# A change to a kernel

A Trainium2 kernel in raw Bass. Each change is traced through the code before it is run; then its result is given, and at the end why.

## The inputs

The reference program's inputs, by name, type and shape:

~~~text
x: float32 [4, 512, 128]
ctx_1024: float32 [4, 32, 128]
mask_BxSxS2_bf1: bool [4, 512, 32]
mask_BxS2_bf1: bool [4, 32]
mask_BxS2_ff1: float32 [4, 32]
L0_xattn_qkv_w: float32 [384, 128]
L0_xattn_qkv_b: float32 [384]
L0_xattn_sa_out_w: float32 [128, 128]
L0_xattn_sa_out_b: float32 [128]
L0_xattn_in_proj_w: float32 [384, 128]
L0_xattn_in_proj_b: float32 [384]
L0_xattn_mha_out_w: float32 [128, 128]
L0_xattn_mha_out_b: float32 [128]
L0_xattn_lin1_w: float32 [512, 128]
L0_xattn_lin1_b: float32 [512]
L0_xattn_lin2_w: float32 [128, 512]
L0_xattn_lin2_b: float32 [128]
L0_xattn_ln1_g: float32 [128]
L0_xattn_ln1_b: float32 [128]
L0_xattn_ln2_g: float32 [128]
L0_xattn_ln2_b: float32 [128]
L0_xattn_ln3_g: float32 [128]
L0_xattn_ln3_b: float32 [128]
L0_ffn_w_switch: float32 [128, 8]
L0_ffn_b_switch: float32 [8]
L0_ffn_w1: float32 [8, 128, 512]
L0_ffn_b1: float32 [8, 512]
L0_ffn_w2: float32 [8, 512, 128]
L0_ffn_b2: float32 [8, 128]
L1_xattn_Wq: float32 [128, 128]
L1_xattn_Wkv: float32 [128, 256]
L1_xattn_Wo: float32 [128, 128]
L1_ffn_slot_query: float32 [1, 16, 128]
L1_ffn_d_Wq: float32 [128, 128]
L1_ffn_d_Wk: float32 [128, 128]
L1_ffn_d_Wv: float32 [128, 128]
L1_ffn_d_Wo: float32 [128, 128]
L1_ffn_d_bq: float32 [128]
L1_ffn_d_bk: float32 [128]
L1_ffn_d_bv: float32 [128]
L1_ffn_d_bo: float32 [128]
L1_ffn_c_Wq: float32 [128, 128]
L1_ffn_c_Wk: float32 [128, 128]
L1_ffn_c_Wv: float32 [128, 128]
L1_ffn_c_Wo: float32 [128, 128]
L1_ffn_c_bq: float32 [128]
L1_ffn_c_bk: float32 [128]
L1_ffn_c_bv: float32 [128]
L1_ffn_c_bo: float32 [128]
L1_ffn_e_ln_g: float32 [16, 128]
L1_ffn_e_ln_b: float32 [16, 128]
L1_ffn_e_W1: float32 [16, 128, 512]
L1_ffn_e_b1: float32 [16, 512]
L1_ffn_e_Wg: float32 [16, 128, 512]
L1_ffn_e_bg: float32 [16, 512]
L1_ffn_e_W2: float32 [16, 512, 128]
L1_ffn_e_b2: float32 [16, 128]
L2_xattn_Wq: float32 [64, 128]
L2_xattn_Wk: float32 [64, 128]
L2_xattn_Wv: float32 [64, 128]
L2_xattn_Wout: float32 [128, 64]
L2_ffn_w_g: float32 [128, 8]
L2_ffn_c_fc: float32 [8, 128, 512]
L2_ffn_c_proj: float32 [8, 512, 128]
L3_xattn_wq: float32 [128, 128]
L3_xattn_bq: float32 [128]
L3_xattn_wk: float32 [128, 128]
L3_xattn_bk: float32 [128]
L3_xattn_wv: float32 [128, 128]
L3_xattn_bv: float32 [128]
L3_xattn_wo: float32 [128, 128]
L3_xattn_bo: float32 [128]
L3_ffn_router_w: float32 [8, 128]
L3_ffn_w1: float32 [8, 128, 256]
L3_ffn_b1: float32 [8, 256]
L3_ffn_w2: float32 [8, 256, 128]
L3_ffn_b2: float32 [8, 128]
~~~

## The kernel

This version passes the check below. Parts that the changes do not touch are left out, as marked.

~~~python
from contextlib import ExitStack
import numpy as np
import concourse.bass as bass
from concourse import mybir
ALU = mybir.AluOpType
ACT = mybir.ActivationFunctionType
AX = mybir.AxisListType
F32 = mybir.dt.float32
BF16 = mybir.dt.bfloat16
F32R = mybir.dt.float32r
U8 = mybir.dt.uint8
U32 = mybir.dt.uint32
P = 128
B = 4
S = 512
D = 128
NK = 32
C = S // P
E = 8
SE = 16
SLOTS = 16
# ... lines 22 to 27 left out
ATT = {
# ... lines 29 to 55 left out
SEQ0 = [("stats", None, "x"), ("scale", "xn"), ("fuse",), ("turn", "xn", D, None, None), ("keys",), ("out", "L0so"),
# ... lines 57 to 60 left out
        ("stats", "out", "r"), ("scale", "x3"), ("gain",), ("stats", "x3", "x"), ("scale", "xn"),
        ("turn", "xn", D, None, None), ("router", "wr0"),
        ("count", "m0"), ("invert",)]
SEQ1 = [("stats", "m0", "x", "only"), ("turn", "x", D, None, None), *folded("L1"),
        ("stats", "out2", "x"), ("scale", "xn"), ("turn", "xn", D, None, "CB"), ("project", "Dk"), ("values",),
# ... lines 66 to 73 stand in the diff
LEAD = 6
BUSY_TURN = (4, 5, 5, 4)
NORM_X3 = 4
X3_SCALE = [q for q in SEQ0 if q[0] == "scale"].index(("scale", "x3"))
# ... lines 78 to 86 left out
ALL_TURNS = [q[1] for q in SEQ0 + SEQ1 + SEQ2 + SEQ3 if q[0] == "turn"]
MIX_TURN = {q[3:]: i for i, q in enumerate(ALL_TURNS) if q.startswith("mix")}
def tiles_of(k):
    return BY_TOKEN[ALL_TURNS[k][3:]] if ALL_TURNS[k].startswith("mix") else tuple(range(B))
def told(k):
# ... lines 92 to 108 stand in the diff
           ("L2q", 128), ("L2k", 64), ("L2v", 64),
           ("L3q", 128), ("L3k", 128), ("L3v", 128), ("L3o", 128),
           ("Dq", 128), ("Dk", 128), ("Dv", 128), ("Do", 128),
           ("CBq", 128), ("CBk", 128), ("CBv", 128), ("CBo", 128),
           ("wr0", 8), ("wr2", 8), ("wr3", 8)]
# ... lines 114 to 143 left out
SQ_AT, SQ_N = places(SQUARES)
# ... lines 145 to 178 left out
def build(nc, ins, out):
    ctx = ExitStack()
    with ctx:
        def sb(name, shape, dt=F32):
            return ctx.enter_context(nc.sbuf_tensor(name, shape, dt))
        def under(name, shape, dt=F32R):
# ... lines 185 to 191 left out
        xs = r_[:, :].rearrange("p (a d) -> p a d", d=D + 1)
# ... lines 193 to 195 left out
        xT = sb("xT", [P, B, S])
# ... lines 197 to 204 left out
        wout2 = sb("wout2", [64, D])
# ... lines 206 to 233 left out
        for n in ("L0", "CB"):
            a = ATT[n]
            KB[n] = by_b(kv[:, 0:B * a["R"]])
            KR[n] = by_b(kr[:, 0:B * a["R"]])
# ... lines 238 to 245 stand in the diff
        rz = sb("rz", [P, S])
# ... lines 247 to 254 left out
        kts = sb("kts", [P, B * NK])
        rep = sb("rep", [P, B, P])
        vr = sb("vr", [P, B, D])
# ... lines 258 to 264 stand in the diff
        kf_t = xT[:, 0, 0:2 * B * NK]
        madd_t = sb("madd_t", [P, B, C, NK])
        madd2 = sb("madd2", [P, B, NK])
        m3c = sb("m3c", [P, B])
        m3r = sb("m3r", [P, B, NK], F32R)
        row0_r = sb("row0_r", [P, 1], F32R)
        neg = sb("neg", [P, NEG_N], F32R)
        lg = sb("lg", [P, B * C, E])
# ... lines 273 to 276 left out
        oh = sb("oh", [P, 2 * B * C, E], BF16)
        tri = sb("tri", [P, P], BF16)
        ones = sb("ones", [P, P], BF16)
        negmean = sb("negmean", [P, B * C])
# ... lines 281 to 301 left out
        pair = rep[:, 0:2, :].rearrange("p a (h s) -> p (a h) s", s=SLOTS)
# ... lines 303 to 326 left out
        tok_d = {"m2": nc.dram_tensor("tok2", (E * CAP2, D + 1), F32, kind="Internal").ap()}
        res_d = {"m0": nc.dram_tensor("res0", (B * S, D), F32, kind="Internal").ap(),
                 "m2": nc.dram_tensor("res2", (2 * B * S, D), F32, kind="Internal").ap()}
        ps = [ctx.enter_context(nc.psum_tensor(f"ps{i}", [P, 512], F32)) for i in range(8)]
# ... lines 331 to 356 left out
        var_ready, rstd_ready = tile_sems("var_ready"), tile_sems("rstd_ready")
# ... lines 358 to 361 left out
        out_mm = sem("out_mm")
# ... lines 363 to 367 left out
        f_mm, f_sb, f_exp = sem("f_mm"), sem("f_sb"), sem("f_exp")
# ... lines 369 to 372 left out
        centred = sem("centred")
        dq_mm, qblk_ready, dv_mm, dv_sb, da_mm, att_ready = (
            sem(n) for n in ("dq_mm", "qblk_ready", "dv_mm", "dv_sb", "da_mm", "att_ready"))
        dmax, dnorm, dp_mm, dp_sb = (tile_sems(n) for n in ("dmax", "dnorm", "dp_mm", "dp_sb"))
        nm_ready, tok_act = sem("nm_ready"), sem("tok_act")
# ... lines 378 to 382 left out
        def W(name):
            return sq[:, slice(*SQ_AT[name])]
# ... lines 385 to 389 left out
        def K(name):
            return con[:, slice(*CON_AT[name])]
        ident = K("ident")
        def bc(ap, shape, axes):
            for i in axes:
                ap = ap.unsqueeze(i)
            return ap.to_broadcast(shape)
        units0 = {"m0": 0, "whole": 4 * E, "m2": 4 * E + C * (B - 1)}
        done0 = {"m0": 0, "whole": E, "m2": E + B - 1}
        cols = lambda c: slice(P * c, P * c + P)
        KV = {"L0": 0, "CB": 1, "L3": 2}
        vf_t = {"L1": rep[:, :, :].rearrange("p b (c h k) -> p b c h k", c=2, h=2),
# ... lines 402 to 419 left out
        for a in PLACED.values():
# ... lines 421 to 424 left out
            a["gb"] = a["nb"] * a["eg"]
# ... lines 426 to 431 stand in the diff
            return big[:, 2:4, t, :].rearrange("p g (c n) -> p g c n", c=C)[:, :, c, :]
# ... lines 433 to 447 left out
        def _(sp):
# ... lines 449 to 455 left out
            sp.dma_start(wout2[:, :], ins["wout2"]).then_inc(ld_w2, 16)
# ... lines 457 to 465 left out
            sp.dma_start(mask2[:, :, :], ins["mask2"].to_broadcast([P, B * NK]).rearrange("p (b k) -> p b k", b=B)).then_inc(ld_s, 16)
            sp.dma_start(mask3[:, :, :], ins["mask3"].to_broadcast([P, B * NK]).rearrange("p (b k) -> p b k", b=B)).then_inc(ld_s, 16)
# ... lines 468 to 529 left out
        def _(pe):
            mm = nc.tensor.matmul
            n = dict(turn=0, proj=0, smax=0, att=0, blk=0, g=0, h=0, normed=0, after_average=0, mix=0, raw=0)
# ... lines 533 to 539 stand in the diff
                mixes = src.startswith("mix")
                n["raw"] += src == "x"
                tok, raw_k = told(k), n["raw"]
                normed = None if n["after_average"] or mixes or src == "x" else n["normed"] - 1
                n["after_average"] = 0
                def stage(t):
# ... lines 546 to 553 left out
                    if normed is not None:
                        pe.wait_ge(tok_act, 4 * normed + t + 1)
# ... lines 556 to 562 left out
                        last = nc.tensor.transpose(ps[2 * t + (src == "xs")][:, cols(c)], from_, ident)
                    last.then_inc(turned, 1)
                return stage
            def project(name):
# ... lines 567 to 570 left out
                def stage(t):
                    pe.wait_ge(xT_ready, turns(k, t))
                    mm(ps[2 * t + 1][0:width, :], w, xT[:, t, :], start=True, stop=True).then_inc(proj_mm, 1)
# ... lines 574 to 590 left out
            def up(f):
                k, blk = n["turn"] - 1, n["blk"]
                n["blk"] += 1
                def stage(t):
                    if f == 0:
                        pe.wait_ge(xT_ready, turns(k, t))
                        pe.wait_ge(ld_w2, 32)
                    if f >= 2:
                        pe.wait_ge(blk_sb[t], blk - 1)
                    mm(ps[2 * t + 1 - f % 2][:, :], W("L0l1")[:, cols(f)], xT[:, t, :], start=True, stop=True).then_inc(blk_mm[t], 1)
# ... lines 601 to 603 left out
                def stage(t):
                    pe.wait_ge(blk_sb[t], blk)
                    for c in range(C):
                        for f in range(4):
                            last = mm(ps[2 * t + 1][:, cols(c)], big[:, f, t, cols(c)], W("L0l2")[:, cols(f)], start=f == 0, stop=f == 3)
                    last.then_inc(out_mm, 1)
# ... lines 610 to 636 left out
                def stage(t):
                    pe.wait_ge(s_max[t], smax)
                    for c in range(C):
                        last = nc.tensor.transpose(ps[2 * t][0:H, cols(c)], mx[:, C * t + c, 0:H], ident)
                    last.then_inc(m_turned, 1)
                n["att"] += 1
                return stage
            def prob(name, g0):
                a = ATT[name]
                RB, H, PD, m = (a[i] for i in ("RB", "H", "PD", "at_once"))
# ... lines 647 to 649 left out
                def stage(t):
# ... lines 651 to 656 left out
                    for g in range(g0, g0 + m):
                        mine = slice(rows * g, rows * (g + 1))
# ... lines 659 to 663 left out
            def mix(name):
# ... lines 665 to 670 left out
                mine = lambda j: K(name + "_of")[:, 32 * j % (hb * dh):32 * j % (hb * dh) + 32]
                def stage(t):
# ... lines 673 to 688 left out
                                  start=True, stop=True)
# ... lines 690 to 700 stand in the diff
                    last.then_inc(s_mm[t], 1)
# ... lines 702 to 704 left out
            def fout(name):
                k = n["turn"] - 1
                def stage(t):
                    pe.wait_ge(xT_ready, turns(k, t))
                    for i in range(ATT[name]["H"]):
                        for j in range(2):
                            half_ = slice(64 * j, 64 * j + 64)
                            w = VF[name].shape[2]
                            last = mm(ps[2 * t + j][:, w * i:w * (i + 1)], big[half_, 0, t, 256 + P * i:256 + P * (i + 1)], VF[name][half_, t, :],
                                      start=True, stop=True)
                    last.then_inc(out_mm, 1)
# ... lines 716 to 726 stand in the diff
                return stage
            def values():
                k = n["turn"] - 1
                def stage(t):
                    pe.wait_ge(xT_ready, turns(k, t))
                    for c in range(C):
                        last = mm(ps[2 * t][:, cols(c)], xT[:, t, cols(c)], W("Dv"), start=True, stop=True)
                    last.then_inc(dv_mm, 1)
                return stage
            def dscore(g):
# ... lines 737 to 746 left out
            def dturn():
                def stage(t):
                    for g in range(2):
                        pe.wait_ge(dnorm[t], g + 1)
                        for c in range(C):
                            last = nc.tensor.transpose(ps[2 * t + 1 - g][:, cols(c)], big[:, g, t, cols(c)], ident)
                        last.then_inc(dp_mm[t], 1)
                return stage
            def daverage():
                def stage(t):
                    pe.wait_ge(dp_sb[t], 2)
                    o = ps[2 * t][:, 0:2 * P]
                    for c in range(C):
                        last = mm(o, r[:, C * t + c, :], probs_T(t, c), start=c == 0, stop=c == C - 1)
                    last.then_inc(da_mm, 1)
# ... lines 762 to 764 left out
            def count(name):
# ... lines 766 to 788 left out
            def fuse():
                def stage(t):
                    if t == 0:
                        pe.wait_ge(ld_vo, 16)
                        pe.wait_ge(ld_c, 32)
                        mm(ps[7][:, 0:D], W("L0v"), W("L0so"), start=True, stop=True)
                        mm(ps[7][:, D:2 * D], V("L0bv").to_broadcast([P, P]), W("L0so"), start=True, stop=True).then_inc(fuse_mm, 1)
                return stage
            def keys():
                def stage(t):
                    if t == 0:
                        pe.wait_ge(ld_w, 16)
                        pe.wait_ge(fused, 2)
                        prepare("L0", keys_in)
                return stage
            def sum_fetched():
                def stage(t):
                    pe.wait_ge(back[t], 16 * 2)
                    for c in range(C):
                        for q in range(2):
                            last = mm(ps[2 * t][:, cols(c)], diagonal(B * C * q + C * t + c), yg[:, t, q, c, :], start=q == 0, stop=q == 1)
                    last.then_inc(out_mm, 1)
                return stage
            make = dict(sum=sum_fetched, turn=turn, project=project, fuse=fuse, keys=keys, out=out_tokens, up=up, down=down, score=score, maxima=maxima, prob=prob,
                        mix=mix, fscore=fscore, fsoft=fsoft, fout=fout, router=router, values=values, dscore=dscore, dturn=dturn,
                        daverage=daverage, count=count, invert=invert, scale=scale)
            def prepare(name, keys):
# ... lines 816 to 820 left out
                mm(ps[kb_][0:a["PD"], 0:B * a["nk"]], W(name + "k"), keys, start=True, stop=True).then_inc(k_mm, 1)
# ... lines 822 to 831 left out
            def fold_weights():
                for i, (w, m) in enumerate((("L1k", P), ("L1v", P), ("L2k", 64), ("L2v", 64))):
                    last = mm(ps[0][0:m, cols(i)], W(w), keys_in, start=True, stop=True)
                last.then_inc(f_mm, 1)
                pe.wait_ge(f_sb, 1)
                pe.wait_ge(centred, 1)
                low, high = slice(0, 64), slice(64, P)
                mm(ps[1][:, cols(0)], W("L1q")[low, :], kf_t[low, cols(0)], start=True, stop=True)
                mm(ps[5][:, cols(0)], W("L1q")[high, :], kf_t[high, cols(0)], start=True, stop=True)
                mm(ps[1][:, cols(1)], W("L2q")[low, :], kf_t[low, cols(1)], start=True, stop=True)
                mm(ps[5][:, P:P + E], rz[:, 0:P], W("wr2"), start=True, stop=True).then_inc(f_mm, 1)
            def fold_values():
# ... lines 844 to 850 stand in the diff
                for c in range(nb):
                    mm(ps[1][:, 0:(nb + 1) * E], ones[:, :], bc(oh[:, c, :], [P, nb + 1, E], [1]), start=c == 0, stop=False)
# ... lines 853 to 928 left out
                        last = nc.tensor.transpose(ps[b // 4][:, cols(b % 4)], xg[:, g % 2, b * (D + 1):b * (D + 1) + D] if name == "m2" else xg0[:, g * gb + b, :], ident)
# ... lines 930 to 1047 left out
            def slot_experts():
# ... lines 1049 to 1051 left out
                mm(ps[0][:, 0:D], attT[:, :], W("Do"), start=True, stop=True).then_inc(slot_mm, 1)
# ... lines 1053 to 1089 left out
            wavefront(make, SEQ0)
            placed("m0", 0, ld_m0, [])
            pe.wait_ge(gy_st[1], stores("m0", PLACED["m0"]["n"] // 2))
# ... lines 1093 to 1099 stand in the diff
            wavefront(make, SEQ3)
            mixture(w3, 256, ld_m3, b2_blocks)
        @block.scalar
        def _(act):
            A = nc.scalar.activation
            n = dict(turn=0, proj=0, blk=0, h=0, moe=0, norm=0, scale=0, smax=0)
            def turn(src, width, affine, fold):
                k = n["turn"]
                n["turn"] += 1
                def stage(t):
# ... lines 1110 to 1112 left out
                    if affine:
                        A(xT[:, t, :], ps[2 * t][:, :], ACT.Identity, bias=V("b" + affine), scale=V("g" + affine)).then_inc(xT_ready, 1)
                    elif src == "soft":
                        A(big[:, 0, t, 256:256 + P * width], ps[2 * t][:, 0:P * width], ACT.Identity).then_inc(xT_ready, 1)
                    elif src == "xs":
                        A(xT[:, t, :], ps[2 * t + 1][:, :], ACT.Identity).then_inc(xT_ready, 1)
                        A(qTR[:, t, :], ps[2 * t + 1][:, :], ACT.Identity).then_inc(x_high, 1)
                    else:
                        A(xT[:, t, :], ps[2 * t][:, :], ACT.Identity).then_inc(xT_ready, 1)
# ... lines 1122 to 1128 left out
                def stage(t):
                    act.wait_ge(proj_mm, 4 * k + t + 1)
                    A(qT[:, t, :], ps[2 * t + 1][:, :], ACT.Identity, bias=V(bias) if bias else 0.0).then_inc(proj_ready, 1)
                    if name in ("L0q", "CBq", "L3q"):
                        A(qR[:, t, :], ps[2 * t + 1][:, :], ACT.Identity,
                          bias=V(bias) if bias else 0.0).then_inc(qR_ready, 1)
# ... lines 1135 to 1147 left out
                return stage
            def fsoft(name):
# ... lines 1150 to 1156 stand in the diff
                        last = A(mine, mine, ACT.Exp, scale=rstd[:, c:c + 1])
                    last.then_inc(f_exp, 1)
                return stage
            def counted(name, u=None):
                n["smax"] += 1
            def up(f):
                blk = n["blk"]
                n["blk"] += 1
                def stage(t):
                    act.wait_ge(blk_mm[t], blk + 1)
                    A(big[:, f, t, :], ps[2 * t + 1 - f % 2][:, :], ACT.Relu, bias=V("L0bl1", f)).then_inc(blk_sb[t], 1)
                return stage
            def dscore(g):
                blk = n["blk"]
                n["blk"] += 1
                def stage(t):
                    act.wait_ge(dmax[t], g + 1)
                    A(big[:, g, t, :], ps[2 * t + 1 - g][:, :], ACT.Exp, bias=dm[:, t, g:g + 1],
                      scale=ATT["CB"]["scale"], accum_out=dsum[:, t, g:g + 1]).then_inc(blk_sb[t], 1)
                return stage
            def dturn():
                def stage(t):
                    for g in range(2):
                        act.wait_ge(dp_mm[t], g + 1)
                        A(big[:, 2 + g, t, :], ps[2 * t + 1 - g][:, :], ACT.Identity).then_inc(dp_sb[t], 1)
                return stage
            def stats(added, dst, raw=None):
                n["norm"] += 1
                return None
            def scale(where):
                k, norm = n["scale"], n["norm"]
# ... lines 1188 to 1190 left out
                def stage(t):
                    act.wait_ge(nm_ready, 4 * k + t + 1)
                    for c in range(C * t + (C - ACT_SHARE if where == "xn" else 0), C * t + C):
                        last = A(dst[:, c, 0:D], src[:, c, :], ACT.Identity, bias=negmean[:, c:c + 1], scale=rstd[:, c:c + 1])
                    last.then_inc(tok_act, 1)
                return stage
            def router(name):
# ... lines 1198 to 1207 left out
            def keys():
                def stage(t):
                    if t == B - 1:
                        round_keys("L0")
# ... lines 1212 to 1251 left out
                def stage(t):
                    for f in range(2):
                        mix_unit(0, t, f)
# ... lines 1255 to 1278 left out
            A(eu, uu, ACT.Silu).then_inc(e_silu, 1)
# ... lines 1280 to 1286 stand in the diff
            whole_expert(ACT.Gelu, (B - 1,))
            wavefront(make, SEQ3)
# ... lines 1289 to 1291 left out
        def _(dve):
# ... lines 1293 to 1295 left out
            def link(i):
                n["chain"] += 1
                i.then_inc(dve_chain, 1)
                dve.wait_ge(dve_chain, n["chain"])
            def chunks(t):
                return slice(C * t, C * t + C)
            def stats(added, dst, raw=None):
                n["norm"] += 1
                n["raw"] += bool(raw)
                fold, out_k, raw_k = n["fold"], n["out"], n["raw"]
# ... lines 1306 to 1308 left out
                def stage(t):
                    tt = chunks(t)
                    def summed(i):
                        if not raw:
                            link(i)
                            return
                        i.then_inc(sum_ready, 1)
                        dve.wait_ge(sum_ready, 4 * raw_k + t - 3)
                    if fold:
                        dve.wait_ge(res_ready, 4 * (fold - 1) + t + 1)
                    if added == "out":
                        dve.wait_ge(out_mm, 4 * out_k + t + 1)
# ... lines 1321 to 1325 left out
                    elif added == "out2":
                        dve.wait_ge(out_mm, 4 * out_k + t + 1)
                        for j in range(2):
                            mine = slice(C * t + 2 * j, C * t + 2 * j + 2)
# ... lines 1330 to 1336 left out
                    elif added == "m2":
                        dve.wait_ge(out_mm, 4 * out_k + t + 1)
# ... lines 1339 to 1348 left out
                    i.then_inc(var_ready[t], 1)
                return stage
            def scale(where):
                k = n["norm"]
                src = r if where == "xn" and k in (2, 3) else x
                dst = {"xn": xn}.get(where)
# ... lines 1355 to 1361 stand in the diff
                    i.then_inc(tok_ready, 1)
                return stage
            def turn(src, width, affine, fold):
# ... lines 1365 to 1367 left out
            def score(name, u):
                a = ATT[name]
                R, H, cpu = (a[i] for i in ("R", "H", "cpu"))
                n["smax"] += 1
                smax = n["smax"]
                def stage(t):
                    dve.wait_ge(s_mm[t], smax)
                    c0 = C * t + u * cpu
                    src = ps[2 * t + u % 2][:, 0:cpu * R].rearrange("p (c h k) -> p c h k", c=cpu, h=H)
                    v.tensor_reduce(mx[:, c0:c0 + cpu, 0:H], src, AX.X, ALU.max).then_inc(s_max[t], 1)
                return stage
            def maxima(name):
                H, att = ATT[name]["H"], n["att"]
                n["att"] += 1
                def stage(t):
                    dve.wait_ge(m_turned, 4 * att + t + 1)
                    v.tensor_copy(mT[0:H, t, :], ps[2 * t][0:H, :]).then_inc(mT_ready, 1)
                return stage
            def fscore(name):
                n["smax"] += 1
# ... lines 1388 to 1394 stand in the diff
                    link(v.tensor_reduce(top, soft(name, t), AX.X, ALU.max))
                    v.tensor_tensor(soft(name, t), soft(name, t), bc(top, [P, C, H, NK], [3]), ALU.subtract).then_inc(s_max[t], 1)
                return stage
            def fsoft(name):
                f, H = n["soft"], ATT[name]["H"]
                n["soft"] += 1
                def stage(t):
                    dve.wait_ge(f_exp, 4 * f + t + 1)
                    total = rs[:, chunks(t), 0:H]
                    link(v.tensor_reduce(total, soft(name, t), AX.X, ALU.add))
                    link(v.reciprocal(total, total))
                    v.tensor_tensor(soft(name, t), soft(name, t), bc(total, [P, C, H, NK], [3]), ALU.mult).then_inc(tok_ready, 1)
                return stage
            def mix(name):
# ... lines 1409 to 1411 left out
                G, hb, dh, H = (ATT[name][i] for i in ("G", "hb", "dh", "H"))
                turn_k = told(MIX_TURN[name])
                def by_token(t):
                    if name == "L0":
                        dve.wait_ge(res_ready, 4 * (fold - 1) + t + 1)
                    for j in range(2):
                        dve.wait_ge((z_mm, av_mm)[j], 4 * k + t + 1)
                        mine = slice(C * t + 2 * j, C * t + 2 * j + 2)
                        both = ps[2 * t + j][:, 0:2 * G * (hb * dh + hb)].rearrange("p (a n) -> p a n", a=2 * G)
# ... lines 1421 to 1426 left out
                def stage(t):
# ... lines 1428 to 1434 left out
                    dve.wait_ge(av_mm, 4 * att + t + 1)
# ... lines 1436 to 1441 stand in the diff
                    dve.wait_ge(lg_mm, 4 * k + t + 1)
                    s_ = ps[2 * t + 1][:, 0:C * E].rearrange("p (c e) -> p c e", e=E)
# ... lines 1444 to 1454 stand in the diff
                    dve.wait_ge(dv_mm, t + 1)
                    v.tensor_copy(r[:, chunks(t), :], ps[2 * t][:, :].rearrange("p (c d) -> p c d", c=C)).then_inc(dv_sb, 1)
                return stage
            def dscore(g):
                blk = dblk0 + g
                def stage(t):
                    dve.wait_ge(blk_mm[t], blk + 1)
                    link(v.tensor_reduce(dm[:, t, g:g + 1], ps[2 * t + 1 - g][:, :], AX.X, ALU.max))
                    v.tensor_scalar(dm[:, t, g:g + 1], dm[:, t, g:g + 1], -ATT["CB"]["scale"], None, ALU.mult).then_inc(dmax[t], 1)
                return stage
            dblk0 = sum(banks_used(q) for q in SEQ0 + SEQ1)
            def normed():
                def stage(t):
                    for g in range(2):
                        dve.wait_ge(blk_sb[t], dblk0 + g + 1)
                        link(v.reciprocal(drs[:, t, g:g + 1], dsum[:, t, g:g + 1]))
                        v.tensor_scalar(big[:, g, t, :], big[:, g, t, :], drs[:, t, g:g + 1], None, ALU.mult).then_inc(dnorm[t], 1)
                return stage
            def daverage():
# ... lines 1474 to 1483 left out
            def first_largest(src, dst, kk):
                m = kk.stop - kk.start
                link(v.tensor_reduce(gm[:, kk], src, AX.X, ALU.max))
                link(v.tensor_tensor(gt[:, kk, :], src, bc(gm[:, kk], [P, m, E], [2]), ALU.is_equal))
                link(v.tensor_tensor(gt[:, kk, :], gt[:, kk, :], bc(K("first"), [P, m, E], [1]), ALU.mult))
                link(v.tensor_reduce(gs[:, kk], gt[:, kk, :], AX.X, ALU.max))
                v.tensor_tensor(dst, gt[:, kk, :], bc(gs[:, kk], [P, m, E], [2]), ALU.is_equal).then_inc(oh_ready, 1)
# ... lines 1491 to 1499 left out
            def count(name):
                k = 0 if name == "m0" else 1
                def stage(t):
                    dve.wait_ge(cum_mm, 4 * k + t + 1)
                    counted = ps[2 * t][:, 0:C * E].rearrange("p (c e) -> p c e", e=E)
# ... lines 1505 to 1522 left out
            def prepared(name):
# ... lines 1524 to 1536 left out
                RB, PD = a["RB"], a["PD"]
# ... lines 1538 to 1544 left out
            def fuse():
                def stage(t):
                    if t == 0:
                        dve.wait_ge(fuse_mm, 1)
                        v.tensor_tensor(W("L0v"), ps[7][:, 0:D], ident, ALU.add).then_inc(fused, 1)
                        dve.wait_ge(ld_r0, 16)
                        v.tensor_tensor(ROW("so_b"), ROW("so_b"), ps[7][:, D:2 * D], ALU.add).then_inc(fused, 1)
                return stage
            def keys():
                def stage(t):
                    if t == 0:
                        dve.wait_ge(ld_r, 32)
                        prepared("L0")
                return stage
            def heads():
# ... lines 1560 to 1567 left out
            def up(f):
                if f != 1:
                    return None
                def stage(t):
                    if t == 0:
                        dve.wait_ge(ld_w2, 32)
                        at = SQ_AT["L1q"][0]
                        both = sq[:, at:at + 2 * (SQ_AT["L2q"][0] - at)].rearrange("p (i n) -> p i n", i=2)[:, :, 0:D]
                        v.tensor_scalar(rz[:, 0:P], ident, -1.0 / D, None, ALU.add)
                        link(v.tensor_reduce(gm[:, 0:2], both, AX.X, ALU.add))
                        link(v.tensor_scalar(gm[:, 0:2], gm[:, 0:2], 1.0 / D, None, ALU.mult))
# ... lines 1579 to 1585 stand in the diff
                part = lambda i, m: ps[0][0:m, cols(i)].rearrange("p (b k) -> p b k", b=B)
                v.tensor_copy(kf_t[:, cols(0)], ps[0][:, cols(0)])
                v.tensor_copy(kf_t[0:64, cols(1)], ps[0][0:64, cols(2)])
                for c in range(2):
                    v.tensor_tensor(vf_t["L1"][:, :, c, :, :], bc(part(1, P), [P, B, 2, NK], [2]),
                                    bc(K("L1_dim"), [P, B, 2, NK], [1, 3]), ALU.mult)
                v.tensor_copy(vf_t["L2"], bc(part(3, 64), [64, B, C, NK], [2])).then_inc(f_sb, 1)
            def folded_keys():
                dve.wait_ge(f_mm, 2)
                for h in range(2):
# ... lines 1596 to 1608 stand in the diff
                dve.wait_ge(dq_mm, 1)
                link(v.tensor_scalar(dqT[:, :], ps[2][:, 0:SLOTS], V("Dbq"), None, ALU.add))
                v.tensor_tensor(qblk[:, :, :], bc(dqT[:, :], [P, SE, SLOTS], [1]), bc(K("CB_dim"), [P, SE, SLOTS], [2]),
# ... lines 1612 to 1630 left out
            def whole_low_of(t):
# ... lines 1632 to 1634 left out
                v.tensor_tensor(whole_low[:, t % 2, :], xT[:, t, :], qTR[:, t, :].bitcast(F32), ALU.subtract).then_inc(low_ready, 1)
            def whole_out(t):
                dve.wait_ge(gy_mm, done0["last"] + 1 if t == B - 1 else done0["whole"] + t + 1)
                v.tensor_copy(whole_y[:, chunks(t), :], ps[6 + t % 2][:, :].rearrange("p (c d) -> p c d", c=C)).then_inc(gy_sb, 1)
# ... lines 1639 to 1750 left out
            dve.wait_ge(slot_mm, 5)
# ... lines 1752 to 1762 stand in the diff
            whole_low_of(0)
# ... lines 1764 to 1815 left out
        def _(pool):
            g_ = nc.gpsimd
# ... lines 1818 to 1820 left out
            def link(i):
                n["chain"] += 1
                i.then_inc(pool_chain, 1)
                pool.wait_ge(pool_chain, n["chain"])
            def rstd_of(rows, t, width, done):
                tt = slice(C * t, C * t + width)
                link(g_.tensor_scalar(rstd[0:rows, tt], mv[0:rows, tt, 1], EPS, None, ALU.add))
                g_.tensor_tensor(rstd[0:rows, tt], rstd[0:rows, tt], half[0:rows, 0:width], ALU.pow).then_inc(done, 1)
            def stats(added, dst, raw=None):
                n["norm"] += 1
                k = n["norm"]
                def stage(t):
                    pool.wait_ge(var_ready[t], k)
# ... lines 1834 to 1847 stand in the diff
                n["turn"] += 1
                normed = n["scale"] - 1
                if not fold:
                    return None
                def stage(t):
                    pool.wait_ge(tok_ready, 4 * k + t + 1)
                    pool.wait_ge(tok_act, 4 * normed + t + 1)
                    tt = slice(C * t, C * t + C)
# ... lines 1856 to 1869 left out
            def up(f):
# ... lines 1871 to 1874 left out
                def stage(t):
                    tt = slice(C * t, C * t + C)
                    g_.tensor_tensor(x[:, tt, :], x[:, tt, :], bc(ROW("b3"), [P, C, D], [1]), ALU.add).then_inc(b3_in, 1)
                return stage
            def maxima(name):
                if name not in ("CB", "L3"):
                    return None
                mix, w, width, loaded = ("m2", moe_w, 512, ld_m2) if name == "CB" else ("m3", w3, 256, ld_m3)
                def stage(t):
                    if t == 0:
                        pool.wait_ge(loaded, 32 * E)
                    if name == "L3" or t < 2:
                        for e in (2 * t, 2 * t + 1):
                            split_expert(mix, w, width, e)
# ... lines 1889 to 1897 left out
            def router(name):
# ... lines 1899 to 1901 left out
                def stage(t):
                    pool.wait_ge(x_high, B + t + 1)
                    g_.tensor_tensor(xnR[:, t, :], xT[:, t, :], qTR[:, t, :].bitcast(F32), ALU.subtract).then_inc(x_low, 1)
                return stage
            def count(name):
                def stage(t):
                    pool.wait_ge(oh_ready, t + 1)
                    tt = slice(C * t, C * t + C)
                    g_.tensor_tensor(named[:, tt, :, :], bc(oh[:, tt, :], [P, C, 2, E], [2]),
                                     bc(K("pair")[:, 2 * C * t:2 * C * t + 2 * C].rearrange("p (c j) -> p c j", j=2), [P, C, 2, E], [3]),
                                     ALU.mult).then_inc(named_ready, 1)
# ... lines 1913 to 1931 left out
                def stage(t):
                    if t == 0:
                        pool.wait_ge(cleared, 48)
                    pool.wait_ge(idx_ready, 4 * k + t + 1)
                    pool.wait_ge(tok_act, 4 * xs_scaled + t + 1)
                    for c in range(C * t, C * t + C):
                        send(name, c)
# ... lines 1939 to 1955 left out
            def values_by_heads(name):
# ... lines 1957 to 1971 left out
                g_.tensor_copy(VZ[name][:, :, :, a["hb"] * dh:], bc(sel, [P, nz, G, a["hb"]], [1, 1])).then_inc(kv_ready, 1)
# ... lines 1973 to 1975 left out
            def heads():
                fold = residual.pop()
                def stage(t):
                    if t == 0:
                        values_by_heads("L0")
                    fold(t)
# ... lines 1982 to 1984 left out
            def keys():
                def stage(t):
                    if t == 0:
                        keys_by_heads("L0")
                return stage
            make = dict(keys=keys, heads=heads, project=project, count=count, stats=stats, scale=scale, turn=turn, up=up, maxima=maxima, fscore=fscore, router=router)
# ... lines 1991 to 2000 left out
            g_.memset(zero[:, D:D + 1], SKIP).then_inc(zeroed, 1)
            g_.memset(attT[:, :], 0.0).then_inc(zeroed, 1)
            g_.memset(half[:, :], -0.5).then_inc(minus_half, 1)
# ... lines 2004 to 2011 left out
            g_.memset(hTm[:, :], 0.0).then_inc(slot_zero, 1)
# ... lines 2013 to 2015 left out
            g_.memset(uTm[:, :, :], 0.0).then_inc(slot_zero, 1)
            pool.wait_ge(slot_rows, 6)
            repeat("CB", oT[:, :, :])
# ... lines 2019 to 2025 stand in the diff
            pool.wait_ge(sent, SENT)
            by_heads("L3")
            deliver("m2", 1)
            wavefront(make, SEQ3)
# ... lines 2030 to 2094 left out
~~~

## The check

Each version is built for the chip and then run in the instruction-level simulator with its race detector on. The run must end, and the outputs must be finite and agree with the reference within bounds. A version can fail by a data race, a semaphore race, a deadlock, NaN or inf, wrong values, a read of memory that it has not written, or a refusal by the build. The simulator fills memory that was never written with NaN and refuses most reads of bytes that still belong to an earlier tile.

## Change 1, to the kernel above

~~~diff
--- before.py
+++ after.py
@@ -66,8 +66,8 @@
         ("dscore", 0), ("dscore", 1), ("dnorm",), ("dturn",), ("daverage",)]
 SEQ2 = [*attention("CB"), ("out", "CBo"),
         ("stats", "out", "x", "only"), ("turn", "x", D, None, None), *folded("L2"),
-        ("stats", "out2", "x", "also"), ("turn", "x", D, None, None), ("router", "wr2"), ("count", "m2"), ("place", "m2"), ("turn", "xs", D, None, None)]
-CHOICE = SEQ2.index(("router", "wr2"))
+        ("choose",), ("stats", "out2", "x", "also"), ("router", "wr2"), ("count", "m2"), ("turn", "xs", D, None, None)]
+CHOICE = SEQ2.index(("choose",))
 SEQ3 = [("sum",), ("stats", "m2", "x"), ("scale", "xn"), ("turn", "xn", D, None, "L3"), ("project", "L3q"), *attention("L3"),
         ("out", "L3o"), ("stats", "out", "x"), ("scale", "xn"), ("turn", "xn", D, None, None), ("router", "wr3"), ("gap",), ("first",)]
 AHEAD = 2 * B
@@ -92,17 +92,18 @@
     return sum(q not in ("x", "xs") for q in ALL_TURNS[:k])
 def turns(k, t):
     return sum(len(tiles_of(i)) for i in range(k)) + sum(i <= t for i in tiles_of(k))
-def wavefront(make, seq, late=None, rising=None):
-    stages = [make[name](*how) if name in make else None for name, *how in seq]
+def staged(make, seq):
+    return [make[name](*how) if name in make else None for name, *how in seq]
+def skewed(stages, seq, late=None):
     for step in range(len(stages) + B - 1):
         order = list(reversed(range(B)))
         if late and 0 <= step - B + 1 < len(seq) and seq[step - B + 1][0] == late:
             order = order[1:] + order[:1]
-        if rising and step >= rising:
-            order = list(range(B))
         for t in order:
             if 0 <= step - t < len(stages) and stages[step - t]:
                 stages[step - t](t)
+def wavefront(make, seq, late=None):
+    skewed(staged(make, seq), seq, late)
 SQUARES = [("L0v", 128), ("L0so", 128), ("L0q", 128), ("L0k", 128), ("L0mv", 128), ("L0o", 128),
            ("L0l1", 512), ("L0l2", 512),
            ("L1q", 128), ("L1k", 128), ("L1v", 128), ("L1o", 128),
@@ -238,8 +239,9 @@
             VZ[n] = kv[:, NL0:NL0 + B * (D + a["H"])].rearrange("p (b g n) -> p b g n", b=B, g=a["G"])
             VZ_AT[n] = lambda t: t
         KR["L3"] = kvR
-        KF = {n: sb("kf_" + n, [P, B, ATT[n]["R"]]) for n in ("L1", "L2")}
-        VF = {"L1": sb("vf_L1", [P, B, D]), "L2": sb("vf_L2", [P, B, 2 * D])}
+        KF = {"L1": sb("kf_L1", [P, B, ATT["L1"]["R"]]), "L2": sb("kf_L2", [P, B, NK + E])}
+        VF = {"L1": sb("vf_L1", [P, B, D]), "L2": sb("vf_L2", [P, B, 2 * D + 2 * E])}
+        vf_turned = xT[:, 1, :]
         n3 = len(BY_TOKEN["L3"])
         VZ["L3"] = VF["L1"][:, :, :].rearrange("p a b -> p (a b)")[:, 0:n3 * (D + 16)].rearrange("p (b g n) -> p b g n", b=n3, g=4)
         VZ_AT["L3"] = BY_TOKEN["L3"].index
@@ -258,7 +260,7 @@
         st = sb("st", [P, B * C, 6])
         mv = sb("mv", [P, B * C, 2])
         rstd = sb("rstd", [P, B * C])
-        half = sb("half", [P, C])
+        half = sb("half", [P, 2 * C])
         early = sb("early", [P, 1])
         mx = sb("mx", [P, B * C, 16])
         rs = sb("rs", [P, B * C, 16])
@@ -426,6 +428,9 @@
             a["pieces"] = 1 if a["cap"] <= 512 else 2
             a["N"] = a["cap"] // a["pieces"]
         done0["last"] = done0["m2"] + PLACED["m2"]["n"] * PLACED["m2"]["nb"]
+        PAIRED = sum(q[0] == "stats" for q in SEQ0 + SEQ1 + SEQ2)
+        def rstds(t, k):
+            return k - (t == 2 and k >= PAIRED)
         def soft(name, t):
             return big[:, 0, t, 0:C * ATT[name]["R"]].rearrange("p (c h k) -> p c h k", c=C, h=ATT[name]["H"])
         def probs_T(t, c):
@@ -533,7 +538,7 @@
             source = {"xn": xn, "xs": xs, "x": x}
             wq = {"L0q": W("L0q"), "Dk": W("Dk"), "CBq": W("CBq"), "L3q": W("L3q")}
             wout = {"L0so": W("L0v"), "L0o": W("L0o"), "CBo": W("CBo"), "L3o": W("L3o")}
-            wr = {k: W(k) for k in ("wr0", "wr2", "wr3")}
+            wr = {k: W(k) for k in ("wr0", "wr3")}
             def turn(src, width, affine, fold):
                 k = n["turn"]
                 n["turn"] += 1
@@ -690,11 +695,11 @@
                     last.then_inc(av_mm, 1)
                 return stage
             def fscore(name):
-                k, R = n["turn"] - 1, ATT[name]["R"]
+                k, R = n["turn"] - 1, KF[name].shape[2]
                 n["smax"] += 1
                 def stage(t):
                     pe.wait_ge(xT_ready, turns(k, t))
-                    pe.wait_ge(f_sb, 3)
+                    pe.wait_ge(f_sb, 5)
                     for q in range(C):
                         c = chunk_at(name, q)
                         last = mm(ps[2 * t + 1][:, R * q:R * (q + 1)], xT[:, t, cols(c)], KF[name][:, t, :], start=True, stop=True)
@@ -716,11 +721,11 @@
                 return stage
             def router(name):
                 k = n["turn"] - 1
-                n["normed"] += name == "wr2"
+                if name == "wr2":
+                    n["normed"] += 1
+                    return None
                 def stage(t):
                     pe.wait_ge(xT_ready, turns(k, t))
-                    if name == "wr2" and t == 0:
-                        pe.wait_ge(centred, 2)
                     for c in range(C):
                         last = mm(ps[2 * t + 1][:, c * E:(c + 1) * E], xT[:, t, cols(c)], wr[name], start=True, stop=True)
                     last.then_inc(lg_mm, 1)
@@ -844,7 +849,12 @@
                 for b in range(B):
                     mm(ps[3][:, cols(b)], vf_t["L1"][:, b, :, :, :].rearrange("p c h k -> p (c h k)"), W("L1o"), start=True, stop=True)
                 for b in range(B):
-                    last = mm(ps[4][:, cols(b)], vf_t["L2"][:, b, :, :].rearrange("p c k -> p (c k)"), wout2[:, :], start=True, stop=True)
+                    mm(ps[4][:, cols(b)], vf_t["L2"][:, b, :, :].rearrange("p c k -> p (c k)"), wout2[:, :], start=True, stop=True)
+                mm(ps[5][:, :], wout2[:, :], vf_t["L2"].rearrange("p b c k -> p (b c k)"), start=True, stop=True).then_inc(f_mm, 1)
+                pe.wait_ge(centred, 2)
+                pe.wait_ge(f_sb, 3)
+                for b in range(B):
+                    last = mm(ps[1][:, E * b:E * b + E], vf_turned[:, cols(b)], W("wr2"), start=True, stop=True)
                 last.then_inc(f_mm, 1)
             def count_second():
                 nb = B * C
@@ -1093,7 +1103,12 @@
             keep_busy(ps[2], BUSY - 4)
             wavefront(make, SEQ1)
             slot_experts()
-            wavefront(make, SEQ2, None, CHOICE)
+            stages = staged(make, SEQ2)
+            skewed(stages[:CHOICE], SEQ2)
+            *_, counted, rows_turned = stages
+            for t in range(B):
+                counted(t)
+                rows_turned(t)
             placed("m2", 1, ld_m2, ["L3"])
             whole_expert(ld_m2, True)
             keep_busy(ps[2], BUSY_RETURN)
@@ -1150,7 +1165,7 @@
                 smax, norm, R = n["smax"], n["norm"], ATT[name]["R"]
                 def stage(t):
                     act.wait_ge(s_max[t], smax)
-                    act.wait_ge(rstd_ready[t], norm)
+                    act.wait_ge(rstd_ready[t], rstds(t, norm))
                     for q in range(C):
                         c = C * t + chunk_at(name, q)
                         mine = big[:, 0, t, R * q:R * (q + 1)]
@@ -1280,7 +1295,16 @@
             act.wait_ge(e_h, 2)
             A(eg, gg, ACT.Silu).then_inc(e_silu, 1)
             round_keys("CB")
-            wavefront(make, SEQ2, None, CHOICE)
+            stages = staged(make, SEQ2)
+            skewed(stages[:CHOICE], SEQ2)
+            *_, scaled, _, rows_turned = stages
+            for t in range(2):
+                scaled(t)
+                rows_turned(t)
+            for t in range(2, B):
+                scaled(t)
+            for t in range(2, B):
+                rows_turned(t)
             chances()
             whole_expert(ACT.Gelu, range(B - 1))
             placed("m2", 1, ACT.Gelu, None)
@@ -1355,7 +1379,7 @@
                 if where == "x3":
                     return None
                 def stage(t):
-                    dve.wait_ge(rstd_ready[t], k)
+                    dve.wait_ge(rstd_ready[t], rstds(t, k))
                     for c in range(C - ACT_SHARE):
                         i = v.tensor_scalar(dst[:, C * t + c, 0:D], src[:, C * t + c, :], mv[:, C * t + c, 0:1],
                                             rstd[:, C * t + c:C * t + c + 1], ALU.subtract, ALU.mult)
@@ -1388,7 +1412,12 @@
                 smax, H = n["smax"], ATT[name]["H"]
                 def stage(t):
                     dve.wait_ge(s_mm[t], smax)
-                    s_ = ps[2 * t + 1][:, 0:C * ATT[name]["R"]].rearrange("p (c h k) -> p c h k", c=C, h=H)
+                    if name == "L1":
+                        s_ = ps[2 * t + 1][:, 0:C * ATT[name]["R"]].rearrange("p (c h k) -> p c h k", c=C, h=H)
+                    else:
+                        both = ps[2 * t + 1][:, 0:C * (NK + E)].rearrange("p (c n) -> p c n", c=C)
+                        s_ = both[:, :, 0:NK].unsqueeze(2)
+                        v.tensor_copy(lg[:, chunks(t), :], both[:, :, NK:])
                     mask = bc(madd_t[:, t, :, :], [P, C, H, NK], [2]) if name == "L1" else bc(madd2[:, t, :], [P, C, H, NK], [1, 1])
                     top = mx[:, chunks(t), 0:H]
                     link(v.tensor_tensor(soft(name, t), s_, mask, ALU.add))
@@ -1436,6 +1465,8 @@
                     v.tensor_tensor(xT[:, t, :], ps[2 * t][:, :], rz[:, :], ALU.mult).then_inc(tok_ready, 1)
                 return stage
             def router(name):
+                if name == "wr2":
+                    return None
                 k = n["lg"]
                 n["lg"] += 1
                 def stage(t):
@@ -1444,11 +1475,18 @@
                     if name == "wr0":
                         link(v.tensor_tensor(lg[:, chunks(t), :], s_, bc(ROW("sw_b"), [P, C, E], [1]), ALU.add))
                         first_largest(lg[:, chunks(t), :], oh[:, chunks(t), :], chunks(t))
-                    elif name == "wr3":
+                    else:
                         v.tensor_copy(lg[:, chunks(t), :], s_).then_inc(lg_read, 1)
-                    else:
-                        link(v.tensor_copy(lg[:, chunks(t), :], s_))
-                        first_largest(lg[:, chunks(t), :], oh[:, chunks(t), :], chunks(t))
+                return stage
+            def choose():
+                out_k = n["out"]
+                def stage(t):
+                    dve.wait_ge(out_mm, 4 * out_k + t + 1)
+                    for j in range(2):
+                        mine = slice(C * t + 2 * j, C * t + 2 * j + 2)
+                        i = v.tensor_tensor(lg[:, mine, :], lg[:, mine, :], ps[2 * t + j][:, 2 * D:2 * D + 2 * E].rearrange("p (c e) -> p c e", c=2), ALU.add)
+                    link(i)
+                    first_largest(lg[:, chunks(t), :], oh[:, chunks(t), :], chunks(t))
                 return stage
             def values():
                 def stage(t):
@@ -1579,7 +1617,7 @@
                         v.tensor_tensor(both, both, bc(gm[:, 0:2], [P, 2, D], [2]), ALU.subtract).then_inc(centred, 1)
                 return stage
             make = dict(count=count, stats=stats, scale=scale, turn=turn, score=score, maxima=maxima, fscore=fscore, fsoft=fsoft, router=router,
-                        up=up, values=values, dscore=dscore, dnorm=normed, daverage=daverage, mix=mix, fuse=fuse, keys=keys, heads=heads)
+                        up=up, values=values, dscore=dscore, dnorm=normed, daverage=daverage, mix=mix, fuse=fuse, keys=keys, heads=heads, choose=choose)
             def fold_keys():
                 dve.wait_ge(f_mm, 1)
                 dve.wait_ge(kv_ready, 1)
@@ -1596,13 +1634,20 @@
                     v.tensor_scalar(KF["L1"][:, :, NK * h:NK * h + NK], ps[1 + 4 * h][:, cols(0)].rearrange("p (b k) -> p b k", b=B),
                                     ATT["L1"]["scale"], None, ALU.mult)
                 v.tensor_copy(W("wr2"), ps[5][:, P:P + E]).then_inc(centred, 1)
-                v.tensor_scalar(KF["L2"][:, :, :], ps[1][:, cols(1)].rearrange("p (b k) -> p b k", b=B),
+                v.tensor_copy(KF["L2"][:, :, NK:], bc(ps[5][:, P:P + E], [P, B, E], [1]))
+                v.tensor_scalar(KF["L2"][:, :, 0:NK], ps[1][:, cols(1)].rearrange("p (b k) -> p b k", b=B),
                                 ATT["L2"]["scale"], None, ALU.mult).then_inc(f_sb, 1)
             def folded_values():
                 dve.wait_ge(f_mm, 3)
+                v.tensor_copy(vf_turned, ps[5][:, :]).then_inc(f_sb, 1)
                 v.tensor_copy(VF["L1"][:, :, :], ps[3][:, :].rearrange("p (b d) -> p b d", b=B))
                 for c in range(2):
                     i = v.tensor_scalar(VF["L2"][:, :, D * c:D * c + D], ps[4][:, :].rearrange("p (b d) -> p b d", b=B),
+                                        K("parity")[:, c:c + 1], None, ALU.mult)
+                i.then_inc(f_sb, 1)
+                dve.wait_ge(f_mm, 4)
+                for c in range(2):
+                    i = v.tensor_scalar(VF["L2"][:, :, 2 * D + E * c:2 * D + E * c + E], ps[1][:, 0:B * E].rearrange("p (b e) -> p b e", b=B),
                                         K("parity")[:, c:c + 1], None, ALU.mult)
                 i.then_inc(f_sb, 1)
             def slot_queries():
@@ -1752,11 +1797,25 @@
             v.tensor_copy(oT[:, :, :].rearrange("p b (k j) -> p b k j", j=4),
                           slot_cols(ps[7][:, 0:P], "b k j")[:, :, 0:QK, :]).then_inc(slot_rows, 1)
             prepared("CB")
-            wavefront(make, SEQ2, "mix", CHOICE)
+            stages = staged(make, SEQ2)
+            skewed(stages[:CHOICE], SEQ2, "mix")
+            choose_, summed, _, placed_, _ = stages[CHOICE:]
+            summed(0)
+            summed(1)
+            choose_(0)
+            placed_(0)
+            summed(2)
+            summed(3)
+            choose_(1)
+            placed_(1)
+            choose_(2)
+            choose_(3)
+            placed_(2)
+            placed_(3)
             second_largest(False)
             first_largest(lg2[:, :, :], oh[:, nb:2 * nb, :], slice(0, nb))
-            for t in range(B):
-                dve.wait_ge(rstd_ready[t], n["norm"])
+            for t in (0, 1, 3):
+                dve.wait_ge(rstd_ready[t], rstds(t, n["norm"]))
             v.tensor_tensor(ga[:, :, :], ga[:, :, :], bc(rstd[:, :], [P, nb, E], [2]), ALU.mult).then_inc(gate_e, 1)
             dve.wait_ge(oh_ready, 2 * B + 1)
             link(v.tensor_tensor(lg2[:, :, :], oh[:, 0:nb, :], oh[:, nb:2 * nb, :], ALU.add))
@@ -1834,14 +1893,17 @@
                     if raw == "only":
                         rstd_of(P, t, C, rstd_ready[t])
                         return
-                    tt = slice(C * t, C * t + C)
+                    pair = k == PAIRED and t == 3
+                    if pair:
+                        pool.wait_ge(var_ready[2], k)
+                    tt = slice(C * (t - pair), C * t + C)
                     n["chain"] += 1
                     g_.tensor_scalar(rstd[:, tt], mv[:, tt, 1], EPS, None, ALU.add).then_inc(pool_chain, 1)
                     g_.tensor_scalar(negmean[:, tt], mv[:, tt, 0], -1.0, None, ALU.mult)
                     pool.wait_ge(pool_chain, n["chain"])
-                    g_.tensor_tensor(rstd[:, tt], rstd[:, tt], half[:, :], ALU.pow).then_inc(rstd_ready[t], 1)
-                    pool.wait_ge(rstd_ready[t], k)
-                    g_.tensor_tensor(negmean[:, tt], negmean[:, tt], rstd[:, tt], ALU.mult).then_inc(nm_ready, 1)
+                    g_.tensor_tensor(rstd[:, tt], rstd[:, tt], half[:, 0:C * (1 + pair)], ALU.pow).then_inc(rstd_ready[t], 1)
+                    pool.wait_ge(rstd_ready[t], rstds(t, k))
+                    g_.tensor_tensor(negmean[:, tt], negmean[:, tt], rstd[:, tt], ALU.mult).then_inc(nm_ready, 1 + pair)
                 return stage
             def turn(src, width, affine, fold):
                 k = told(n["turn"])
@@ -2019,7 +2081,15 @@
             by_heads("CB")
             repeat("L3", heads_in)
             link(g_.tensor_copy(xs[:, :, D], K("tokid")))
-            wavefront(make, SEQ2, None, CHOICE)
+            stages = staged(make, SEQ2)
+            skewed(stages[:CHOICE], SEQ2)
+            _, deviation, _, sent_away, _ = stages[CHOICE:]
+            deviation(0)
+            deviation(1)
+            sent_away(0)
+            deviation(3)
+            for t in range(1, B):
+                sent_away(t)
             pool.wait_ge(idx_ready, 2 * B + 1)
             for j in range(B * C, 2 * B * C):
                 send("m2", j)
~~~

### Trace

1. Hunks in order.
- SEQ2 loses the second ("turn","x"), ("place","m2"); gains ("choose",); CHOICE now indexes it.
- `wavefront` splits into `staged`/`skewed`; `rising` goes.
- KF["L2"] becomes [P,4,40], VF["L2"] [P,4,272]; `vf_turned = xT[:, 1, :]`.
- `half` becomes [P,8].
- `PAIRED` and `rstds` adjust counts of rstd_ready[2].
- PE: `fscore` width 40 and f_sb 5; `router` returns None for wr2; `fold_values` gains a ps[5] product and four ps[1] products, f_mm 3 and 4; explicit tail.
- ACT: `fsoft` wait, explicit tail.
- DVE: `scale` wait, `fscore` copies lg, `router`, `choose`, `folded_keys`, `folded_values`, explicit tail.
- Pool: paired `stats`, `nm_ready` by 1 + pair, explicit tail.

2. Does the algebra hold? `folded_keys` puts the centred wr2 (ps[5][:, P:P+E], made by `rz` = ident − 1/D) in KF["L2"][:, :, 32:40]. Score q lands at ps[2t+1][:, 40q:40q+40], at most 160 columns, one bank. DVE reads `both[:, :, 0:NK].unsqueeze(2)`, [P,4,1,32], and copies columns 32:40 to lg. That copy uses position q as chunk number, so it needs `chunk_at("L2", q)` = q; the definition is left out. `fout` gives a check: for L2, w = 272 and H = 1, half j holds rows q = 2j, 2j+1, and `parity` sends q = 2j+c to column block c, which `stats` adds to chunks C*t+2j onward. That is q in natural order, so identity is what the printed layout demands.

3. The value half: ps[5] = wout2ᵀ·vf, [128 dims, 512]; `vf_turned[:, cols(b)]` as stationary with W("wr2") as moving gives [128 rows, 8] in ps[1][:, 8b:8b+8]. Then VF["L2"][:, :, 256+8c:264+8c] takes it under parity. `choose` reads ps[2t+j][:, 256:272] as (c e). A 272-column product is 1088 bytes, inside a 2 KiB bank. The choice survives omission of the positive rstd. Whether `stats("out2")` adds a bias too cannot be seen in its left-out lines.

4. Semaphore f_sb: `fold_keys` 1, `folded_keys` 2, vf_turned 3, VF 4, the logit columns 5; `fscore` waits 5. f_mm: 1, 2, then 3 on the ps[5] product, 4 on the last ps[1] product. PE waits f_sb 3 between 3 and 4; DVE supplies it straight after f_mm 3 and then waits 4. The exchange closes by itself. PE now stalls inside `fold_values` until DVE arrives at `folded_values`, which formerly it did not there; the call sites are left out, so a cycle there cannot be shown.

5. Is the ps[5] write ordered behind its readers? `folded_keys` reads ps[5][:, cols(0)] for KF["L1"], then ps[5][:, P:P+E] twice, after f_mm 2. The new `mm(ps[5][:, :], wout2...)` comes before `pe.wait_ge(centred, 2)`, and `fold_values` has no earlier wait: its body starts with the ps[3] loop. Eight fp32 products precede it, which is time but not order. The Trainium skill says a TensorE write and a VectorE read of one bank and quadrant together raise an error. So if `fold_weights` and `fold_values` run back to back, this is a race. Their callers are not in the printed main program (SEQ0, `placed`, SEQ1, ...), so they sit in left-out lines, plausibly at separate points, where waits on DVE results would close it. This stays open.

6. ps[1] is safe against `folded_keys`: the write comes after f_sb 3, and DVE reads ps[1] before its f_sb 2. W("wr2") is covered by centred 2.

7. Is xT[:, 1, :] free at that time? DVE writes it after f_mm 3, and PE's earlier router reads precede that on an engine whose matmuls complete in order. The next ACT write to it is SEQ1's turn, after transposes issued behind the vf_turned reads. The neighbouring `kf_t` is in tile 0, with no overlap. wout2 was awaited by `pe.wait_ge(ld_w2, 32)` in `up(0)`.

8. Paired deviation: Pool calls `deviation` for 0, 1 and 3. At t = 3 and k = PAIRED, tt = 8:16, `half[:, 0:8]` was all filled by `g_.memset(half[:, :], -0.5)`, and var_ready[2] and [3] are both awaited. rstd_ready[2] thus is one short; `rstds(2, k)` = k−1 is used by Pool and DVE `scale`, and DVE's ga wait skips tile 2 because tile 3 covers it. nm_ready goes 4k+1, 4k+2, 4k+4; ACT's tile 2 waits 4k+3 and passes at 4k+4 with both tiles ready. An increment of 2 on a compute instruction is unusual: the skill's key constraints say compute semaphores go by 1. Nothing printed shows the builder refusing 2, so this is a small risk.

9. Tail unpacking: stages[CHOICE:] is choose, stats, router, count, turn. PE takes the last two. ACT takes router (its xs scaling, judging by PE's `n["normed"] += 1`), then turn. DVE and Pool take positions 0, 1, 3 and 1, 3. None names an absent stage so far as shown; "place" was in none of the printed maps.

10. Trip through the queues. DVE summed 0, 1 → Pool deviation 0, 1 → ACT scaled(0). DVE choose_(0) raises oh_ready → PE counted(0) → DVE placed_(0) → Pool sent_away(0), also needing tok_act from scaled(0). PE rows_turned(0) → ACT rows_turned(0) → scaled(1). DVE summed 2, 3 feed deviation(3). choose_(1) frees counted(1), then placed_(1), rows_turned(1). Last: choose_ 2, 3, counted(2), rows_turned(2), counted(3), and placed_ 2, 3 end it; ACT has done scaled 2, 3 before rows 2, 3. No cycle.

11. Banks in the tail: counted(t) writes ps[2t] and rows_turned(t) writes ps[2t+1]. Both were last read by summed(t) and choose_(t), and choose_ issues its oh_ready after both reads, the second one linked, on a FIFO engine. PE's exact oh_ready wait is in left-out lines, but it needs oh of that tile anyway.

12. Removed items: lg_mm now counts wr0 and wr3 on both sides, since DVE returns before `n["lg"] += 1` and PE makes no product. sum_ready is raised in order 0 to 3 for "also", as `4 * raw_k + t - 3` needs; PE's raw count only follows the two remaining "x" turns. `choose` has lg in SBUF and one PSUM input, legal for VectorE.

13. Weighing: the counts and the tail close. The riskiest new access is the ps[5] write in `fold_values`; no printed line closes it, the likeliest closure being waits between the two fold calls, and a failure there would be a data race. A stall between PE and DVE round the new f_sb 3 handshake ranks next, then the increment by 2. The forecast is a pass, with that race as the main alternative.

Verdict before the run: it passes the check (chance of passing: 63 in 100).

### Result

The version passed the check. It also gave the right result on a Trainium2 chip.

## Why change 1 passed

A near version failed with a data race:

~~~text
PsumBankConflict: PSUM bank conflict (core 0): DVE READ(ps2) and the earlier PE WRITE(ps2) both use PSUM bank 2, partitions 0-31, and nothing orders them: the earlier instruction is PE instruction #460 and engine DVE is only synchronized with PE instructions through #450.
Prior Instruction I-882 :  PE Matmult out=[dt.float32@ps2_set:[[512, 128], [1, 512]]] in=[dt.bfloat16@tri_set:[[128, 128], [0, 4], [1, 128]], dt.bfloat16@ones_set:[[128, 128], [1, 128]]] start_tensor_calc=True stop_tensor_calc=True tile_size=(128, 128) tile_position=(0, 0) 
[cut]
~~~

From that version to this one:

~~~diff
--- before.py
+++ after.py
@@ -855,5 +855,5 @@
                 pe.wait_ge(f_sb, 3)
                 for b in range(B):
-                    last = mm(ps[2][:, E * b:E * b + E], vf_turned[:, cols(b)], W("wr2"), start=True, stop=True)
+                    last = mm(ps[1][:, E * b:E * b + E], vf_turned[:, cols(b)], W("wr2"), start=True, stop=True)
                 last.then_inc(f_mm, 1)
             def count_second():
@@ -1648,5 +1648,5 @@
                 dve.wait_ge(f_mm, 4)
                 for c in range(2):
-                    i = v.tensor_scalar(VF["L2"][:, :, 2 * D + E * c:2 * D + E * c + E], ps[2][:, 0:B * E].rearrange("p (b e) -> p b e", b=B),
+                    i = v.tensor_scalar(VF["L2"][:, :, 2 * D + E * c:2 * D + E * c + E], ps[1][:, 0:B * E].rearrange("p (b e) -> p b e", b=B),
                                         K("parity")[:, c:c + 1], None, ALU.mult)
                 i.then_inc(f_sb, 1)
~~~

The place most easily broken is the small logit product of `fold_values`, because DVE reads its bank while PE goes on. In the near version it sat in `ps[2]`. The message reports a DVE read of `ps2` against a PE product of `tri` and `ones` over 512 columns, PE #460, while DVE is ordered only through #450. That writer is likely `keep_busy(ps[2], BUSY - 4)`: its body is left out. The wait `dve.wait_ge(f_mm, 4)` orders the read after the logit product, and nothing held the later filler product back until DVE had read.

The passing version uses `ps[1]`, which no printed `keep_busy` call names. In SEQ1 the turn of tile 0 writes `ps[0]`; the first writer of `ps[1]` there appears to be `fscore` (the body of `folded` is left out), behind `pe.wait_ge(f_sb, 5)`, and the fifth increment follows the DVE read. On the near side, `pe.wait_ge(f_sb, 3)` puts the product after the older `ps[1]` reads of `folded_keys`. Writers in left-out lines between the fold and SEQ1 cannot be checked.

The deciding rule, in the message and the Trainium skill's PSUM page, is that two engines on one bank and quadrant must be ordered.

The trace in hindsight. Steps 4 and 6 give the two waits that matter, `f_sb` 3 before the `ps[1]` product and 5 before `fscore`, but no step asks which PE write follows the DVE read of `ps[1]`, and `keep_busy` is never looked at. That omission is the near version's fault. Step 5's open doubt over `ps[5]` rested on left-out call sites; the pass shows no conflict reported there. The cycle left open in step 4, the chunk order assumed in step 2, the unseen bias in step 3 and the increment by 2 in step 8 are settled by the pass, on the chip by its own right result.

To carry over. When a product is put in a PSUM bank for another engine to read, list the later writers of that bank too, filler matmuls included, and find for each the wait that follows the read.
